# Start-up of the tensor engine: early matmuls on a zeroed tile, and how the first weight and router loads are split and signalled

A Trainium2 kernel in raw Bass, reviewed for correctness before it was run.

## The reference

~~~python
import numpy as np
import jax
import jax.numpy as jnp
def _softmax(x, axis=-1):
    return jax.nn.softmax(x, axis=axis)
def _gelu(x):
    return jax.nn.gelu(x, approximate=True)
def _silu(x):
    return jax.nn.silu(x)
def _sigmoid(x):
    return jax.nn.sigmoid(x)
def _layernorm(x, axis=-1, eps=1e-05):
    m = jnp.mean(x, axis=axis, keepdims=True)
    v = jnp.var(x, axis=axis, keepdims=True)
    return (x - m) / jnp.sqrt(v + eps)
def _scatter_add(tgt, idx, src, axis=0):
    return tgt.at[idx].add(src)
def _segment_sum(src, seg, n):
    return jax.ops.segment_sum(src, seg, n)
kernel_name = 'mk_adaln_ffn_d2_seqx_r8_1b1389'
def setup_inputs(seed: int=0):
    np.random.seed(seed)
    _w = jnp.asarray
    def _rec_inputs():
        import jax
        import jax.numpy as jnp
        _rk = jax.random.key(seed)
        x = -0.0003929 + 0.9999 * jax.random.normal(jax.random.fold_in(_rk, 1), (64, 32, 512), jnp.float32)
        _lenS = 32 - jax.random.randint(jax.random.fold_in(_rk, 7), (64,), 0, max(1, 32 // 4) + 1, jnp.int32)
        _lenS2 = 32 - jax.random.randint(jax.random.fold_in(_rk, 8), (64,), 0, max(1, 32 // 4) + 1, jnp.int32)
        itok_B_8_3872 = jax.random.randint(jax.random.fold_in(_rk, 11), (64,), 8, 3873, jnp.int32)
        itok_B_3_7 = jax.random.randint(jax.random.fold_in(_rk, 12), (64,), 3, 8, jnp.int32)
        return (x, itok_B_8_3872, itok_B_3_7)
    x, itok_B_8_3872, itok_B_3_7 = _rec_inputs()
    def _L0_cond_setup():
        import math
        import jax, jax.numpy as jnp
        import numpy as np
        H, N, B, L = (32, 64, 16, 512)
        DT_MIN, DT_MAX = (0.001, 0.1)
        def _get_kernel(log_dt, C, log_A_real, A_imag, length):
            Cc = C[..., 0] + 1j * C[..., 1]
            dt = jnp.exp(log_dt)
            A = -jnp.exp(log_A_real) + 1j * A_imag
            dtA = A * dt[:, None]
            P = dtA[:, :, None] * jnp.arange(length, dtype=jnp.float32)
            Cs = Cc * (jnp.exp(dtA) - 1.0) / A
            K = 2.0 * jnp.einsum('hn,hnl->hl', Cs, jnp.exp(P)).real
            return K
        key = jax.random.key(seed)
        ks = jax.random.split(key, 6)
        u = jax.random.normal(ks[0], (B, H, L), dtype=jnp.float32)
        length = jax.random.randint(ks[1], (B,), 0, L)
        log_dt = jax.random.uniform(ks[2], (H,), dtype=jnp.float32) * (math.log(DT_MAX) - math.log(DT_MIN)) + math.log(DT_MIN)
        C = jax.random.normal(ks[3], (H, N, 2), dtype=jnp.float32)
        log_A_real = jnp.log(0.5 * jnp.ones((H, N), dtype=jnp.float32))
        A_imag = math.pi * jnp.broadcast_to(jnp.arange(N, dtype=jnp.float32), (H, N))
        D = jax.random.normal(ks[4], (H,), dtype=jnp.float32)
        return {'u': u, 'length': length, 'log_dt': log_dt, 'C': C, 'log_A_real': log_A_real, 'A_imag': A_imag, 'D': D}
    _L0_cond_all = _L0_cond_setup()
    _L0_cond_in = {k: v for k, v in _L0_cond_all.items() if k in ('log_dt', 'C', 'log_A_real', 'A_imag', 'D')}
    del _L0_cond_all
    def _L0_ffn_setup():
        import jax, jax.numpy as jnp
        import numpy as np
        D_MODEL = 512
        D_FF = 1376
        key = jax.random.key(seed)
        k1, k2, k3, k4 = jax.random.split(key, 4)
        x = jax.random.normal(k1, (2, 256, D_MODEL), dtype=jnp.float32)
        W_gate = jax.random.normal(k2, (D_FF, D_MODEL), dtype=jnp.float32) * D_MODEL ** (-0.5)
        W_up = jax.random.normal(k3, (D_FF, D_MODEL), dtype=jnp.float32) * D_MODEL ** (-0.5)
        W_down = jax.random.normal(k4, (D_MODEL, D_FF), dtype=jnp.float32) * D_FF ** (-0.5)
        return {'x': x, 'W_gate': W_gate, 'W_up': W_up, 'W_down': W_down}
    _L0_ffn_all = _L0_ffn_setup()
    _L0_ffn_in = {k: v for k, v in _L0_ffn_all.items() if k in ('W_gate', 'W_up', 'W_down')}
    del _L0_ffn_all
    def _L1_cond_setup():
        import jax, jax.numpy as jnp
        import numpy as np
        MAX_LORAS, OUT, IN = (8, 512, 512)
        B, S = (4, 256)
        key = jax.random.key(seed)
        k1, k2, k3 = jax.random.split(key, 3)
        x = jax.random.normal(k1, (B, S, IN), dtype=jnp.float32)
        weight = jax.random.normal(k2, (MAX_LORAS, OUT, IN), dtype=jnp.float32) * 0.02
        adapter_ids = jax.random.randint(k3, (B,), 0, MAX_LORAS, dtype=jnp.int32)
        return {'x': x, 'weight': weight, 'adapter_ids': adapter_ids}
    _L1_cond_all = _L1_cond_setup()
    _L1_cond_in = {k: v for k, v in _L1_cond_all.items() if k in ('weight',)}
    del _L1_cond_all
    def _L1_ffn_setup():
        import jax, jax.numpy as jnp
        import numpy as np
        R = 16
        LORA_ALPHA = 16
        SCALING = LORA_ALPHA / R
        key = jax.random.key(seed)
        kx, kr, ka = jax.random.split(key, 3)
        B, S, D, DO, E = (4, 256, 512, 512, 8)
        x = jax.random.normal(kx, (B, S, D), dtype=jnp.float32)
        bound_r = 1.0 / np.sqrt(D)
        route_w = jax.random.uniform(kr, (E, D), jnp.float32, -bound_r, bound_r)
        bound_a = 1.0 / np.sqrt(D)
        A = jax.random.uniform(ka, (E, R, D), jnp.float32, -bound_a, bound_a)
        kb = jax.random.fold_in(key, 7)
        Bw = jax.random.normal(kb, (E, DO, R), dtype=jnp.float32) * 0.02
        return {'x': x, 'route_w': route_w, 'A': A, 'Bw': Bw}
    _L1_ffn_all = _L1_ffn_setup()
    _L1_ffn_in = {k: v for k, v in _L1_ffn_all.items() if k in ('route_w', 'A', 'Bw')}
    del _L1_ffn_all
    return {'x': x, 'itok_B_8_3872': itok_B_8_3872, 'itok_B_3_7': itok_B_3_7, 'L0_cond_log_dt': _L0_cond_in['log_dt'], 'L0_cond_C': _L0_cond_in['C'], 'L0_cond_log_A_real': _L0_cond_in['log_A_real'], 'L0_cond_A_imag': _L0_cond_in['A_imag'], 'L0_cond_D': _L0_cond_in['D'], 'L0_ffn_W_gate': _L0_ffn_in['W_gate'], 'L0_ffn_W_up': _L0_ffn_in['W_up'], 'L0_ffn_W_down': _L0_ffn_in['W_down'], 'L1_cond_weight': _L1_cond_in['weight'], 'L1_ffn_route_w': _L1_ffn_in['route_w'], 'L1_ffn_A': _L1_ffn_in['A'], 'L1_ffn_Bw': _L1_ffn_in['Bw']}
def reference(x, itok_B_8_3872, itok_B_3_7, L0_cond_log_dt, L0_cond_C, L0_cond_log_A_real, L0_cond_A_imag, L0_cond_D, L0_ffn_W_gate, L0_ffn_W_up, L0_ffn_W_down, L1_cond_weight, L1_ffn_route_w, L1_ffn_A, L1_ffn_Bw):
    import jax
    import jax.numpy as jnp
    def _L0_cond_ref(u, length, log_dt, C, log_A_real, A_imag, D):
        import math
        import jax, jax.numpy as jnp
        import numpy as np
        H, N, B, L = (32, 64, 16, 512)
        DT_MIN, DT_MAX = (0.001, 0.1)
        def _get_kernel(log_dt, C, log_A_real, A_imag, length):
            Cc = C[..., 0] + 1j * C[..., 1]
            dt = jnp.exp(log_dt)
            A = -jnp.exp(log_A_real) + 1j * A_imag
            dtA = A * dt[:, None]
            P = dtA[:, :, None] * jnp.arange(length, dtype=jnp.float32)
            Cs = Cc * (jnp.exp(dtA) - 1.0) / A
            K = 2.0 * jnp.einsum('hn,hnl->hl', Cs, jnp.exp(P)).real
            return K
        Bq, Hq, Lq = u.shape
        mask = (jnp.arange(Lq) < length[:, None]).astype(u.dtype)
        u_m = u * mask[:, None, :]
        kernel = _get_kernel(log_dt, C, log_A_real, A_imag, Lq)
        n = 2 * Lq
        k_f = jnp.fft.rfft(kernel, n=n)
        u_f = jnp.fft.rfft(u_m, n=n)
        y = jnp.fft.irfft(u_f * k_f, n=n)[..., :Lq]
        y = y + u_m * D[:, None]
        return y * mask[:, None, :]
    def _L0_ffn_ref(x, W_gate, W_up, W_down):
        import jax, jax.numpy as jnp
        import numpy as np
        D_MODEL = 512
        D_FF = 1376
        out_shape = x.shape[:-1] + (W_down.shape[0],)
        xf = x.reshape(-1, x.shape[-1])
        up = jnp.einsum('td,fd->tf', xf, W_up)
        gate = jax.nn.silu(jnp.einsum('td,fd->tf', xf, W_gate))
        h = gate * up
        y = jnp.einsum('tf,df->td', h, W_down)
        return y.reshape(out_shape)
    def _L1_cond_ref(x, weight, adapter_ids):
        import jax, jax.numpy as jnp
        import numpy as np
        MAX_LORAS, OUT, IN = (8, 512, 512)
        B, S = (4, 256)
        w = weight[adapter_ids]
        return jnp.einsum('bsi,boi->bso', x, w)
    def _L1_ffn_ref(x, route_w, A, Bw):
        import jax, jax.numpy as jnp
        import numpy as np
        R = 16
        LORA_ALPHA = 16
        SCALING = LORA_ALPHA / R
        logits = jnp.einsum('bsd,ed->bse', x, route_w)
        topk_v, topk_idx = jax.lax.top_k(logits, 1)
        E = logits.shape[-1]
        route_weight = jax.nn.one_hot(topk_idx[..., 0], E, dtype=logits.dtype) * topk_v
        h = jnp.einsum('bsd,erd->bser', x, A)
        wh = route_weight[..., None] * h
        out = jnp.einsum('bser,eor->bso', wh, Bw) * SCALING
        return out
    x = x + _L0_ffn_ref(_L0_cond_ref(x, itok_B_8_3872, L0_cond_log_dt, L0_cond_C, L0_cond_log_A_real, L0_cond_A_imag, L0_cond_D), L0_ffn_W_gate, L0_ffn_W_up, L0_ffn_W_down)
    x = x + _L1_ffn_ref(_L1_cond_ref(x, L1_cond_weight, itok_B_3_7), L1_ffn_route_w, L1_ffn_A, L1_ffn_Bw)
    return x
_drawn_inputs = setup_inputs
def setup_inputs(seed=0):
    import zlib
    import numpy as np
    out = dict(_drawn_inputs(seed))
    spreads = {'L0_cond_log_A_real': (-0.6931471824645996, 0.2)}
    factors = {}
    for name, (base, spread) in spreads.items():
        noise = np.random.default_rng([zlib.crc32(name.encode()), seed]).standard_normal(out[name].shape)
        drawn = base * np.exp(spread * noise) if base else spread * noise
        out[name] = jnp.asarray(drawn.astype(out[name].dtype))
    for name, factor in factors.items():
        out[name] = (out[name] * factor).astype(out[name].dtype)
    return out
~~~

## The kernel before

This version passed the check below.

Parts that the change does not touch are left out, as marked.

~~~python
from contextlib import ExitStack
import concourse.bass as bass
from concourse import mybir
ALU = mybir.AluOpType
ACT = mybir.ActivationFunctionType
F32 = mybir.dt.float32
F32R = mybir.dt.float32r
I32 = mybir.dt.int32
AX_X = mybir.AxisListType.X
P = 128
B, H, L = 64, 32, 512
N_STATE = 64
D_FF = 1376
E, R = 8, 16
C = L // P
F = -(-D_FF // P)
ER = E * R
Z = E + ER
NA = 16
NB = L // NA
TOK = B * H
TILE = 512
NT = TOK // TILE
BT = TILE // H
G = TILE // P
HALF = TILE // 2
GB = P // H
PAIRS = H // 2
KROW = P + L
K_ID, K_A, K_B, K_L, K_SIGN, K_OFF, K_RANK, K_END = 0, 128, 144, 176, 180, 181, 182, 190
LOG2E = 1.4426950408889634
LN2_HI = 0.693359375
LN2_LO = -2.12194440054690583e-4
FREE = 1
ROUND = 12582912.0
INV_2PI = 0.15915494309189535
TWO_PI = 6.283185
def build(nc, params, consts, d_skip, lens, ids, ut, xt, wgu, wd, we, ra, b2, out):
    ctx = ExitStack()
    with ctx:
        at = [16512]
        def sb(name, shape, dt, off=None):
            size = 4
            for n in shape[1:]:
                size *= n
            if off is None:
                off, at[0] = at[0], at[0] + -(-size // 32) * 32
            return nc.alloc_sbuf_tensor_at(name, shape, dt, offset=off)
        def region(size):
            off, at[0] = at[0], at[0] + size
            return off
        def sem(name):
            return ctx.enter_context(nc.semaphore(name))
        def ps(name):
            return ctx.enter_context(nc.psum_tensor(name, [P, 512], F32))
        r_whi, r_wlo = region(F * 4096), region(F * 4096)
        r_wd, r_uy, r_y = region(F * 2048), region(H * 1024), region(16384)
        r_h, r_wds, r_gt = region(8192), region(8192), region(4096)
        WD_FIRST = 3
        AW_F = 6
        assert E * C * Z * 4 <= (F - AW_F) * 4096
        r_x1, r_mb = region(8192), region(GB * C * Z * 4)
        r_xn = region(6656)
        w_hi = sb("w_hi", [P, F, 2, C, P], F32R, r_whi)
        w_lo = sb("w_lo", [P, F, 2, C, P], F32R, r_wlo)
        wd_raw = sb("wd_raw", [P, F, L], F32, r_wd)
        uy = sb("uy", [P, H, C, B], F32, r_uy)
        y_hi = sb("y_hi", [P, C, TILE], F32R, r_y)
        y_lo = sb("y_lo", [P, C, TILE], F32R, r_y + 8192)
        h_hi = sb("h_hi", [P, 2, TILE], F32R, r_h)
        h_lo = sb("h_lo", [P, 2, TILE], F32R, r_h + 4096)
        wd_hi = sb("wd_hi", [P, 2, L], F32R, r_wds)
        wd_lo = sb("wd_lo", [P, 2, L], F32R, r_wds + 4096)
        gate_sb = sb("gate_sb", [P, TILE], F32, r_gt)
        prod_sb = sb("prod_sb", [P, TILE], F32, r_gt + 2048)
        x1 = sb("x1", [P, C, TILE], F32, r_x1)
        mb = sb("mb", [P, GB, C, Z], F32, r_mb)
        xt_sb = sb("xt_sb", [P, 2, TILE], F32, r_xn)
        wh = sb("wh", [P, 2, ER], F32, r_xn + 4096)
        wht_hi = sb("wht_hi", [P, TILE], F32R, r_xn)
        wht_lo = sb("wht_lo", [P, TILE], F32R, r_xn + 2048)
        b2_hi = sb("b2_hi", [P, L], F32R)
        b2_lo = sb("b2_lo", [P, L], F32R)
        con = sb("con", [P, K_END], F32)
        id_sb = sb("id_sb", [1, B], I32)
        id_row = sb("id_row", [1, B], I32)
        mx = sb("mx", [P, 2, 1], F32)
        best = sb("best", [P, 2, E], F32)
        cand = sb("cand", [P, 2, E], F32)
        first = sb("first", [P, 2, 1], F32)
        chosen = sb("chosen", [P, 2, E], F32)
        rw = sb("rw", [P, 2, E], F32)
        dk_sb = sb("dk_sb", [1, H], F32)
        toep = sb("toep", [P, 4, 2, L], F32, r_y)
        we_sb = sb("we_sb", [P, 4, C, L], F32, r_wlo + 3 * 4096)
        stage = sb("stage", [P, 4, 2 * C * P], F32, r_x1)
        aw_sb = sb("aw_sb", [P, E, C, Z], F32, r_whi + AW_F * 4096)
        ra_sb = sb("ra_sb", [P, C, Z], F32, r_xn)
        phase = sb("phase", [P, 2048], F32, r_wd)
        whole = sb("whole", [P, 2048], F32, r_wd + 8192)
        expo = sb("expo", [P, 1536], F32, r_wd + 16384)
        u_tab = sb("u_tab", [P, H, NA], F32, r_h)
        v_tab = sb("v_tab", [P, H, NB], F32, r_h + 2048)
        q_tab = sb("q_tab", [P, H, NA], F32, r_h + 6144)
        k_sb = sb("k_sb", [NA, H, NB], F32, r_gt)
        par = sb("par", [P, 5, H], F32, r_wds)
        small = sb("small", [P, 40, H], F32, r_wds + 640)
        b2_raw = sb("b2_raw", [P, L], F32, r_wds + 5760)
        len_sb = sb("len_sb", [P, B], I32, r_wds + 7808)
        mask = sb("mask", [P, C, B], F32, r_h + 6144)
        id_neg = small[0:1, 36:38, :].rearrange("p a h -> p (a h)")
        id_fit = small[0:1, 38:40, :].rearrange("p a h -> p (a h)")
        mb_end = sb("mb_end", [P, G - 1, GB, C, Z], F32, r_uy)
        xt_end = sb("xt_end", [P, 2, TILE], F32, r_uy + (G - 1) * GB * C * Z * 4)
        assert at[0] <= nc.sbuf_top
        zero = sb("zero", [H, P], F32, r_mb + GB * C * Z * 4 - 512)
        ident = con[:, K_ID:K_ID + P]
        gate_ps, up_ps = ps("gate_ps"), ps("up_ps")
        down_ps = [ps(f"down_ps{c}") for c in range(C)]
        s_ps, z_ps = ps("s_ps"), ps("z_ps")
        aw_ps = [[gate_ps, up_ps], [s_ps, z_ps]]
        k_ps = down_ps[0:2]
        k_dram = nc.dram_tensor("k_dram", [H, KROW], F32)
        aw_dram = nc.dram_tensor("aw_dram", [P, E * C * Z], F32)
        par_in, con_in, b2_in, wd_in = sem("par_in"), sem("con_in"), sem("b2_in"), [sem(f"wd_in{i}") for i in range(2)]
        start_in = [sem(f"start_in{i}") for i in range(2)]
        rows_in = sem("rows_in")
        we_part = [sem(f"we_part{i}") for i in range(C)]
        we_in = [sem(f"we_in{i}") for i in range(4)]
        ut_in = sem("ut_in")
        toep_in = [sem(f"toep_in{i}") for i in range(4)]
        stage_in = [sem(f"stage_in{i}") for i in range(4)]
        xt_in = [sem(f"xt_in{i}") for i in range(2)]
        xt_end_in = sem("xt_end_in")
        mb_in = [sem(f"mb_in{i}") for i in range(GB)]
        out_done, last_out = [sem(f"out_done{c}") for c in range(C)], sem("last_out")
        k_out, aw_out = sem("k_out"), sem("aw_out")
        s4d, s4d_em, sin_done, expo_done, exp_done = sem("s4d"), sem("s4d_em"), sem("sin_done"), sem("expo_done"), sem("exp_done")
        s4d_at = {}
        u_done, v_done = sem("u_done"), sem("v_done")
        k_done, k_ready, mask_done, ids_done = sem("k_done"), sem("k_ready"), sem("mask_done"), sem("ids_done")
        aw_done, aw_copied = sem("aw_done"), sem("aw_copied")
        conv_done, y_done = sem("conv_done"), sem("y_done")
        whi_done, wlo_done = sem("whi_done"), sem("wlo_done")
        yhi_done, ylo_done = sem("yhi_done"), sem("ylo_done")
        gate_done, up_done, down_done = sem("gate_done"), sem("up_done"), sem("down_done")
        silu_done, prod_done = sem("silu_done"), sem("prod_done")
        hhi_done, hlo_done, wdhi_done, wdlo_done = sem("hhi_done"), sem("hlo_done"), sem("wdhi_done"), sem("wdlo_done")
        x1_done = sem("x1_done")
        z_done, wh_done, wht_ps, wht_done = sem("z_done"), sem("wh_done"), sem("wht_ps"), sem("wht_done")
        whtlo_done, b2hi_done, b2lo_done, end_down = sem("whtlo_done"), sem("b2hi_done"), sem("b2lo_done"), sem("end_down")
        o_done, out_ready, route = sem("o_done"), sem("out_ready"), sem("route")
        def over(i, n):
            return small[:, i, :].unsqueeze(2).to_broadcast([P, H, n])
        def index(k, n):
            return con[:, k:k + n].unsqueeze(1).to_broadcast([P, H, n])
        def tab(t, at_, n):
            return t[:, at_:at_ + H * n].rearrange("p (h n) -> p h n", n=n)
        Z_SLOTS, ROUTE_SLOTS, WHT_SLOTS, SPLIT_SLOT, OUT_SLOTS = (1, 2, 3, 4), (2, 4), (3, 5), 5, (6, 7, 8, 9)
        END_ORDER = [("down", 0, 0), ("down", 0, 1), ("x1", 0, 0), ("x1", 0, 1), ("down", 1, 0), ("down", 1, 1), ("x1", 1, 0), ("z", 0, 0), ("z", 0, 1),
                     ("x1", 1, 1), ("route", 0, 0), ("z", 1, 0), ("z", 1, 1), ("wht", 0, 0), ("route", 1, 0),
                     ("out", 0, 0), ("out", 0, 1), ("wht", 1, 0), ("out", 1, 0), ("out", 1, 1)]
        def end_bank(a, k):
            return down_ps[2 * a + k]
        block = ctx.enter_context(nc.Block())
        @block.sync
        def _(sp):
            for k in range(2):
                half = slice(k * C // 2, (k + 1) * C // 2)
                sp.dma_start(ra_sb[:, half, :], ra[:, half]).then_inc(start_in[k], 16)
                sp.dma_start(we_sb[:, 0, half, 0:P], we[0][:, half, 0:P]).then_inc(start_in[k], 16)
            sp.dma_start(par[:, :, :], params).then_inc(par_in, 16)
            for k in range(1, C):
                sp.dma_start(we_sb[:, 0, :, k * P:(k + 1) * P], we[0][:, :, k * P:(k + 1) * P]).then_inc(we_part[k], 16)
            sp.dma_start(con[:, :], consts).then_inc(con_in, 16)
            for e in range(1, 4):
                sp.dma_start(we_sb[:, e, :, :], we[e]).then_inc(we_in[e], 16)
            sp.dma_start(dk_sb[:, :], d_skip).then_inc(rows_in, 16)
            sp.dma_start(len_sb[:, :], lens).then_inc(rows_in, 16)
            sp.dma_start(id_sb[:, :], ids).then_inc(rows_in, 16)
            def load_u(q):
                if q:
                    sp.wait_ge(ut_in, 16 * q)
                sp.dma_start(uy[:, 8 * q:8 * q + 8, :, :], ut[:, 8 * q:8 * q + 8]).then_inc(ut_in, 16)
            def load_we(e):
                sp.wait_ge(aw_done, e - 3)
                sp.dma_start(we_sb[:, e % 4, :, :], we[e]).then_inc(we_in[e % 4], 16)
            load_we(4)
            load_we(5)
            load_we(6)
            load_u(0)
            sp.wait_ge(k_ready, 2)
            sp.dma_start(k_dram[:, 0:P], zero[:, :]).then_inc(k_out, 16)
            sp.dma_start(k_dram[:, P:KROW].rearrange("h (a b) -> a h b", a=NA), k_sb[:, :, :]).then_inc(k_out, 16)
            sp.wait_ge(k_out, 32)
            def load_toep(pair):
                if pair >= 4:
                    sp.wait_ge(conv_done, pair - 3)
                sp.dma_start(toep[:, pair % 4, :, :],
                             bass.AP(k_dram, pair * 2 * KROW + 1, [[1, P], [KROW, 2], [1, L]])).then_inc(toep_in[pair % 4], 16)
            def load_w(f):
                if f >= 4:
                    sp.wait_ge(whi_done, f - 3)
                    sp.wait_ge(wlo_done, f - 3)
                sp.dma_start(stage[:, f % 4, :], wgu[f]).then_inc(stage_in[f % 4], 16)
            for pair in range(4):
                load_toep(pair)
            load_u(1)
            for pair in range(4, PAIRS):
                load_toep(pair)
                if pair in (5, 9):
                    load_u(pair // 4 + 1)
                if pair == 13:
                    load_w(0)
            sp.dma_start(b2_raw[:, :], b2).then_inc(b2_in, 16)
            load_w(1)
            load_we(7)
            load_w(2)
            load_w(3)
            sp.dma_start(wd_raw[:, 0:WD_FIRST, :], wd[:, 0:WD_FIRST]).then_inc(wd_in[0], 16)
            load_w(4)
            sp.dma_start(wd_raw[:, WD_FIRST:F, :], wd[:, WD_FIRST:F]).then_inc(wd_in[1], 16)
            load_w(5)
            sp.wait_ge(aw_copied, E)
            sp.dma_start(aw_dram[:, :], aw_sb[:, :, :, :].rearrange("p e c z -> p (e c z)")).then_inc(aw_out, 16)
# ... lines 226 to 276 left out
        def dve_layer1(dve, f, m):
            if f in ROUTE_SLOTS:
                dve_route(dve, m, ROUTE_SLOTS.index(f), z_ps)
            if f == SPLIT_SLOT:
                dve.wait_ge(wht_done, m + 1)
                dve.wait_ge(o_done, m * C + FREE)
                dve.tensor_tensor(wht_lo[:, :], s_ps[:, :], wht_hi[:, :].bitcast(F32), ALU.subtract).then_inc(whtlo_done, 1)
            if f in OUT_SLOTS:
                c = OUT_SLOTS.index(f)
                dve.wait_ge(o_done, m * C + (c + 1 + FREE))
                dve.tensor_tensor(x1[:, c, :], [z_ps, s_ps][c % 2][:, :], x1[:, c, :], ALU.add).then_inc(out_ready, 1)
        def dve_end(dve, step, a, k):
            m = NT - 1
            tok, ds = slice(a * HALF, (a + 1) * HALF), slice(2 * k, 2 * k + 2)
            bank = end_bank(a, k)[:, :].rearrange("p (c t) -> p c t", c=2)
            if step == "x1":
# ... lines 293 to 303 left out
            if step == "wht":
                dve.wait_ge(wht_done, m + a + 1)
                dve.wait_ge(o_done, m * C + FREE)
                dve.tensor_tensor(wht_lo[:, tok], [s_ps, z_ps][a][:, tok], wht_hi[:, tok].bitcast(F32), ALU.subtract).then_inc(whtlo_done, 1)
            if step == "out":
                dve.wait_ge(o_done, m * C + 2 * a + k + 1 + FREE)
# ... lines 310 to 320 left out
        def dve_tile(dve, t, first_tile):
            for f in range(F):
                n = t * F + f
                dve.wait_ge(silu_done, n + 1)
                dve.wait_ge(up_done, n + 1)
                if not (first_tile and f == 0):
                    dve.wait_ge(hhi_done, n)
                    dve.wait_ge(hlo_done, n)
# ... lines 329 to 332 left out
                dve.tensor_tensor(h_lo[:, f % 2, :], prod_sb[:, :], h_hi[:, f % 2, :].bitcast(F32), ALU.subtract).then_inc(hlo_done, 1)
                if first_tile and f + 2 < F:
                    dve_split_w(dve, f + 2)
                if not first_tile:
                    dve_layer1(dve, f, t - 1)
        def dve_x1(dve, t, c):
            dve.wait_ge(down_done, t * F + F)
            dve.wait_ge(xt_in[c % 2], t * (8 * C) + 16 * (c // 2 + 1))
            if not (isinstance(t, int) and t == 0):
                dve.wait_ge(out_done[c], t * 16)
            dve.tensor_tensor(x1[:, c, :], down_ps[c][:, :], xt_sb[:, c % 2, :], ALU.add).then_inc(x1_done, 1)
        def dve_s4d(dve):
# ... lines 345 to 351 left out
            def S(i, w=1):
                return small[:, i:i + w, :]
            def tt(chain, o, a, b, op, wait=True):
                if wait:
                    seen(chain)
                step(chain, dve.tensor_tensor(o, a, b, op))
            def ts(chain, o, a, s1, s2, op0, op1=ALU.bypass):
                seen(chain)
                step(chain, dve.tensor_scalar(o, a, s1, s2, op0, op1) if s2 is not None else dve.tensor_scalar(o, a, s1, None, op0))
            def stt(chain, o, a, s, b, op0, op1, wait=True):
                flat = "p a h -> p (a h)"
                if wait:
# ... lines 364 to 366 left out
            def exp_parts(ch, x, c, t, k, p, s):
# ... lines 368 to 385 left out
                yield
            dve.wait_ge(par_in, 16)
            for _ in exp_parts(s4d, par[:, 0:2, :], S(14, 2), S(0, 2), S(2, 2), S(4, 2), S(6, 2)):
                pass
            stt(s4d, S(4, 2), S(4, 2), 1.0, S(6, 2), ALU.add, ALU.mult)
            dt, ar, ai = S(4), S(5), par[:, 2:3, :]
            al, w_ = S(8), S(9)
            stt(s4d, al, ar, -1.0, dt, ALU.mult, ALU.mult)
# ... lines 394 to 396 left out
            def side():
# ... lines 398 to 410 left out
                step(s4d_em, dve.reciprocal(S(28), S(28)))
                step(s4d_em, dve.tensor_scalar(par[:, 4:5, :], par[:, 4:5, :], con[:, K_SIGN:K_SIGN + 1], None, ALU.mult))
                yield
            em_steps = side()
# ... lines 415 to 430 left out
            em_step()
            ts(s4d, S(11), S(10), ROUND, ROUND, ALU.add, ALU.subtract)
            em_step()
            tt(s4d, S(15), S(10), S(11), ALU.subtract)
            em_step()
            dve.wait_ge(con_in, 16)
            tt(s4d, tab(phase, 1024, NB), over(16, NB), index(K_B, NB), ALU.mult)
            em_step()
            tt(s4d, tab(phase, 0, NA), over(15, NA), index(K_A, NA), ALU.mult, wait=False)
            em_step()
            ts(s4d, phase[:, 512:1024], phase[:, 0:512], 0.25, None, ALU.add)
            em_step()
            ts(s4d, phase[:, 1024:2048], phase[:, 1024:2048], con[:, K_OFF:K_OFF + 1], None, ALU.add)
            em_step()
            ts(s4d, whole[:, :], phase[:, :], ROUND, ROUND, ALU.add, ALU.subtract)
            em_step()
            tt(s4d, phase[:, :], phase[:, :], whole[:, :], ALU.subtract)
            s4d_at["turns"] = count[s4d]
            for _ in em_steps:
                pass
            seen(s4d_em)
            em, pair = S(24), "p a h -> p (a h)"
            dve.wait_ge(sin_done, 2)
            siny, cosy, sinh = S(18), S(19), S(20)
            tt(s4d, S(26), em, cosy, ALU.mult, wait=False)
            tt(s4d, S(30), sinh, sinh, ALU.mult, wait=False)
            stt(s4d, S(27), em, 1.0, siny, ALU.add, ALU.mult, wait=False)
            stt(s4d, S(26), S(30), -2.0, S(26), ALU.mult, ALU.add)
            def twice(i, w=1):
                return (small[:, i, :] if isinstance(i, int) else i).unsqueeze(1).to_broadcast([P, 2, H])
            tt(s4d, S(30, 2), S(26, 2), twice(5), ALU.mult)
            tt(s4d, S(32, 2), S(26, 2), twice(par[:, 2, :]), ALU.mult, wait=False)
            tt(s4d, S(34), S(33), S(30), ALU.subtract)
            tt(s4d, S(35), S(31), S(32), ALU.add, wait=False)
            tt(s4d, S(34, 2), S(34, 2), twice(28), ALU.mult)
            tt(s4d, S(30, 2), S(34, 2), twice(par[:, 3, :]), ALU.mult)
            tt(s4d, S(32, 2), S(34, 2), twice(par[:, 4, :]), ALU.mult, wait=False)
            tt(s4d, S(26), S(30), S(33), ALU.add)
            tt(s4d, S(27), S(31), S(32), ALU.subtract, wait=False)
            dve.wait_ge(sin_done, 3)
            tt(s4d, u_tab[:, :, :], tab(phase, 512, NA), over(26, NA), ALU.mult)
            tt(s4d, q_tab[:, :, :], tab(phase, 0, NA), over(27, NA), ALU.mult, wait=False)
            tt(s4d, u_tab[:, :, :], u_tab[:, :, :], q_tab[:, :, :], ALU.add)
            dve.wait_ge(exp_done, 1)
            seen(s4d)
            dve.tensor_tensor(u_tab[:, :, :], u_tab[:, :, :], tab(expo, 0, NA), ALU.mult).then_inc(u_done, 1)
        @block.vector
        def _(dve):
            dve.sem_inc(wh_done, FREE)
            dve.sem_inc(out_ready, FREE)
            dve_s4d(dve)
            dve.wait_ge(rows_in, 48)
            for i in range(C):
                last = dve.tensor_scalar(mask[:, i, :], len_sb[:, :], con[:, K_L + i:K_L + i + 1], None, ALU.is_gt)
            last.then_inc(mask_done, 1)
            dve.tensor_scalar(id_neg, id_sb[:, :], 0.0, float(E), ALU.is_lt, ALU.mult).then_inc(mask_done, 1)
            dve.wait_ge(mask_done, 2)
            dve.tensor_tensor(id_fit, id_sb[:, :], id_neg, ALU.add).then_inc(mask_done, 1)
            dve.wait_ge(mask_done, 3)
            dve.tensor_scalar(id_row[:, :], id_fit, 0.0, float(E - 1), ALU.max, ALU.min).then_inc(ids_done, 1)
            dve.memset(zero[:, :], 0.0).then_inc(k_ready, 1)
            dve.wait_ge(k_done, 1)
            for i in range(2):
                last = dve.tensor_copy(k_sb[:, i * (H // 2):(i + 1) * (H // 2), :].rearrange("a h b -> a (h b)"), k_ps[i][0:NA, :])
            last.then_inc(mask_done, 1)
            dve.wait_ge(mask_done, 4)
            dve.tensor_tensor(k_sb[0:1, :, 0], k_sb[0:1, :, 0], dk_sb[:, :], ALU.add).then_inc(k_ready, 1)
            def mask_y(pair, s):
                dve.wait_ge(conv_done, pair + 1)
                dve.tensor_tensor(uy[:, bass.ds(pair * 2, 2), :, :].rearrange("p h c b -> p h (c b)"),
                                  down_ps[s][:, :].rearrange("p (h k) -> p h k", h=2),
                                  mask[:, :, :].rearrange("p c b -> p (c b)").unsqueeze(1).to_broadcast([P, 2, C * B]),
                                  ALU.mult).then_inc(y_done, 1)
            with dve.Fori(0, PAIRS // 4 - 1) as i:
                for s in range(4):
                    mask_y(i * 4 + s, s)
            dve_split_w(dve, 0)
            mask_y(PAIRS - 4, 0)
            dve.wait_ge(b2hi_done, 1)
            dve.tensor_tensor(b2_lo[:, :], b2_raw[:, :], b2_hi[:, :].bitcast(F32), ALU.subtract).then_inc(b2lo_done, 1)
            mask_y(PAIRS - 3, 1)
            dve_split_w(dve, 1)
            mask_y(PAIRS - 2, 2)
            mask_y(PAIRS - 1, 3)
            dve.wait_ge(y_done, PAIRS)
            dve_split_y(dve, 0)
            dve_tile(dve, 0, True)
            dve_split_y(dve, 1)
            for c in range(C):
                dve_x1(dve, 0, c)
            with dve.Fori(1, NT - 1) as t:
                dve_tile(dve, t, False)
                dve_split_y(dve, t + 1)
                for c in range(C):
                    dve_x1(dve, t, c)
            dve_tile(dve, NT - 1, False)
            for step, a, k in END_ORDER:
                dve_end(dve, step, a, k)
        def act_wht(act, m, count, bank, tok):
            act.wait_ge(wht_ps, count + FREE)
            act.wait_ge(o_done, m * C + FREE)
# ... lines 532 to 541 left out
        def act_tile(act, t, first_tile):
            for f in range(F):
                n = t * F + f
                act.wait_ge(gate_done, n + 1)
                if not (first_tile and f == 0):
                    act.wait_ge(prod_done, n)
                act.activation(gate_sb[:, :], gate_ps[:, :], ACT.Silu).then_inc(silu_done, 1)
                if first_tile and f + 2 < F:
                    act_split_w(act, f + 2)
                if first_tile and f in (0, WD_FIRST):
                    act.wait_ge(wd_in[f // WD_FIRST], 16)
                if not (first_tile and f < 2):
                    act.wait_ge(down_done, n - 1 if f else n)
                act.activation(wd_hi[:, f % 2, :], wd_raw[:, f, :], ACT.Copy).then_inc(wdhi_done, 1)
                act.wait_ge(prod_done, n + 1)
                act.activation(h_hi[:, f % 2, :], prod_sb[:, :], ACT.Copy).then_inc(hhi_done, 1)
                if f == SPLIT_SLOT and not first_tile:
                    act_wht(act, t - 1, t * 2, s_ps, slice(0, TILE))
        @block.scalar
        def _(act):
# ... lines 562 to 579 left out
            act_split_w(act, 0)
            act.wait_ge(b2_in, 16)
            act.activation(b2_hi[:, :], b2_raw[:, :], ACT.Copy).then_inc(b2hi_done, 1)
            act_split_w(act, 1)
# ... lines 584 to 587 left out
            def next_y(t):
                act.wait_ge(up_done, t * F + F)
                act_split_y(act, t + 1)
            act_tile(act, 0, True)
            next_y(0)
            with act.Fori(1, NT - 1) as t:
# ... lines 594 to 596 left out
            for a in range(2):
                act_wht(act, NT - 1, (NT - 1) * 2 + a + 1, [s_ps, z_ps][a], slice(a * HALF, (a + 1) * HALF))
        @block.gpsimd
        def _(pool):
            pool.wait_ge(con_in, 16)
            pool.wait_ge(s4d, s4d_at["exponent"])
            pool.tensor_tensor(tab(expo, 0, NA), over(13, NA), index(K_A, NA), ALU.mult).then_inc(expo_done, 1)
# ... lines 604 to 614 left out
            END = TOK // P - G
# ... lines 616 to 627 left out
        def pe_z(pe, n, g, bank, mb_in_sb, chunks):
# ... lines 629 to 631 left out
            for c in chunks:
                for j in range(GB):
                    tok = g * P + H * j
                    last = pe.matmul(bank[H * j:H * j + H, (g % 2) * 256:(g % 2) * 256 + Z], x1[:, c, tok:tok + H], mb_in_sb[:, j, c, :],
                                     start=(g % 2 == 0 and c == 0), stop=(c == C - 1), tile_position=(0, H * j), skip_group_check=True)
            return last
        def pe_wht(pe, count, p, bank):
# ... lines 639 to 643 left out
        def pe_out(pe, c, out_ps, tok, start):
            d = slice(c * P, (c + 1) * P)
            pe.matmul(out_ps, b2_hi[:, d], wht_hi[:, tok], start=start, stop=False, skip_group_check=True)
            pe.matmul(out_ps, b2_hi[:, d], wht_lo[:, tok], start=False, stop=False, skip_group_check=True)
            return pe.matmul(out_ps, b2_lo[:, d], wht_hi[:, tok], start=False, stop=True, skip_group_check=True)
        def pe_layer1(pe, f, m):
            if f in Z_SLOTS:
# ... lines 651 to 654 left out
                if g == 2:
                    pe.wait_ge(wh_done, m * 2 + (1 + FREE))
                pe_z(pe, m * G + g, g, z_ps, mb, range(C)).then_inc(z_done, 1)
            if f in WHT_SLOTS:
                p = WHT_SLOTS.index(f)
                pe_wht(pe, m * 2 + (p + 1), p, s_ps)
            if f in OUT_SLOTS:
# ... lines 662 to 665 left out
                if c >= 2:
                    pe.wait_ge(out_ready, m * C + (c - 1 + FREE))
                pe_out(pe, c, [z_ps, s_ps][c % 2][:, :], slice(0, TILE), True).then_inc(o_done, 1)
        def pe_end(pe, step, a, k):
            m = NT - 1
            tok = slice(a * HALF, (a + 1) * HALF)
            if step == "down":
                pe_down_half(pe, NT * F - 1, F - 1, a, k).then_inc(end_down, 1)
# ... lines 674 to 682 left out
            if step == "wht":
                pe.wait_ge(out_ready, m * C + FREE)
                pe_wht(pe, m * 2 + a + 1, a, [s_ps, z_ps][a])
            if step == "out":
                if k == 0:
# ... lines 688 to 701 left out
        def pe_down_chunk(pe, f, c, sums, tok, start):
            d = slice(c * P, (c + 1) * P)
            pe.matmul(sums, wd_hi[:, f % 2, d], h_hi[:, f % 2, tok], start=start, stop=False, skip_group_check=True)
            pe.matmul(sums, wd_hi[:, f % 2, d], h_lo[:, f % 2, tok], start=False, stop=False, skip_group_check=True)
            return pe.matmul(sums, wd_lo[:, f % 2, d], h_hi[:, f % 2, tok], start=False, stop=(f == F - 1), skip_group_check=True)
        def pe_down_half(pe, n, f, a, k):
            pe.wait_ge(wdlo_done, n + 1)
            pe.wait_ge(hlo_done, n + 1)
            for i in range(2):
                last = pe_down_chunk(pe, f, 2 * k + i, end_bank(a, k)[:, i * HALF:(i + 1) * HALF], slice(a * HALF, (a + 1) * HALF),
                                     f == 0 and i == 0)
            return last
        def pe_down(pe, n, f, last_tile):
            pe.wait_ge(wdlo_done, n + 1)
            pe.wait_ge(hlo_done, n + 1)
            for i in range(C):
                if last_tile:
                    last = pe_down_half(pe, n, f, i // 2, i % 2)
                else:
                    last = pe_down_chunk(pe, f, i, down_ps[i][:, :], slice(0, TILE), f == 0)
            last.then_inc(down_done, 1)
        def pe_tile(pe, t, first_tile, last_tile=False):
            for f in range(F):
                n = t * F + f
                if first_tile:
                    pe.wait_ge(whi_done, f + 1)
                    pe.wait_ge(wlo_done, f + 1)
                if not (first_tile and f == 0):
                    pe.wait_ge(silu_done, n)
                pe_gate_up(pe, gate_ps, f, 0, t * C if f == 0 else None).then_inc(gate_done, 1)
                if not (first_tile and f == 0):
                    pe.wait_ge(prod_done, n)
                pe_gate_up(pe, up_ps, f, 1).then_inc(up_done, 1)
                if f == 1 and not first_tile:
                    pe.wait_ge(x1_done, t * C)
                if f:
                    pe_down(pe, n - 1, f - 1, last_tile)
                if not first_tile:
                    pe_layer1(pe, f, t - 1)
            if not last_tile:
                pe_down(pe, t * F + (F - 1), F - 1, False)
        @block.tensor
        def _(pe):
            pe.sem_inc(wht_ps, FREE)
            pe.sem_inc(o_done, FREE)
            def aw(e):
                if e:
                    pe.wait_ge(we_in[e % 4], 16 * (e // 4 + (e % 4 > 0)))
                if e >= 2:
                    pe.wait_ge(aw_copied, e - 1)
                for ic in range(C):
                    if e == 0 and ic:
                        pe.wait_ge(we_part[ic], 16)
                    for oc in range(C):
                        if e == 0 and ic == 0 and oc % 2 == 0:
                            pe.wait_ge(start_in[oc // 2], 32)
                        last = pe.matmul(aw_ps[e % 2][ic // 2][:, (ic % 2) * Z:(ic % 2 + 1) * Z], we_sb[:, e % 4, oc, ic * P:(ic + 1) * P],
                                         ra_sb[:, oc, :], start=(oc == 0), stop=(oc == C - 1))
                last.then_inc(aw_done, 1)
            for e in range(5):
                aw(e)
            pe.wait_ge(u_done, 1)
            pe.wait_ge(v_done, 1)
            for h in range(H):
                bank = k_ps[h // (H // 2)]
                col = (h % (H // 2)) * NB
                last = pe.matmul(bank[0:NA, col:col + NB], u_tab[:, h, :], v_tab[:, h, :], start=True, stop=True)
            last.then_inc(k_done, 1)
            aw(5)
            aw(6)
            pe.wait_ge(ut_in, 16)
            pe.wait_ge(k_ready, 2)
            def conv(pair, s, peeled):
                pe.wait_ge(toep_in[s], (pair - s) * 4 + 16)
                if not peeled:
                    pe.wait_ge(y_done, pair - 3)
                for k in range(2):
                    for d in range(C):
                        last = pe.matmul(down_ps[s][:, k * C * B + d * B:(k + 1) * C * B], toep[:, s, k, d * P:(d + 1) * P],
                                         uy[:, bass.ds(pair * 2 + k, 1), 0:C - d, :].rearrange("p h c b -> p (h c b)"),
                                         start=(k == 0 and d == 0), stop=(d == C - 1), skip_group_check=True)
                last.then_inc(conv_done, 1)
            for s in range(4):
                conv(s, s, True)
            with pe.Fori(1, PAIRS // 4) as i:
                pe.wait_ge(ut_in, i * 16 + 16)
                for s in range(4):
                    conv(i * 4 + s, s, False)
            aw(7)
            pe_tile(pe, 0, True)
            with pe.Fori(1, NT - 1) as t:
                pe_tile(pe, t, False)
            pe.wait_ge(b2lo_done, 1)
            pe_tile(pe, NT - 1, False, last_tile=True)
            for step, a, k in END_ORDER:
                pe_end(pe, step, a, k)
def kernel(**inputs):
    import numpy as np
    import concourse.bacc as bacc
    from concourse.bass_utils import run_bass_kernel_spmd
    def a(name):
        return np.asarray(inputs[name])
    x = a("x")
    ut = x.reshape(B, H, C, P)[:, :, :, ::-1].transpose(3, 1, 2, 0)
    xt = x.reshape(NT, TILE, C, P).transpose(0, 2, 3, 1).reshape(NT * C, P, TILE)
    def pad(w):
        return np.pad(w, ((0, F * P - D_FF), (0, 0)))
    wgu = np.stack([pad(a(n)).reshape(F, P, C, P).transpose(0, 3, 2, 1) for n in ("L0_ffn_W_gate", "L0_ffn_W_up")], 2)
    wd = pad(a("L0_ffn_W_down").T).reshape(F, P, L).transpose(1, 0, 2)
    we = a("L1_cond_weight").reshape(E, C, P, L).transpose(0, 2, 1, 3)
    ra = np.concatenate([a("L1_ffn_route_w"), a("L1_ffn_A").reshape(ER, L)]).T.reshape(C, P, Z).transpose(1, 0, 2)
    b2 = a("L1_ffn_Bw").transpose(0, 2, 1).reshape(ER, L)
    re, im = a("L0_cond_C")[..., 0].T, a("L0_cond_C")[..., 1].T
    def twice(m):
        return np.concatenate([m, m])
    params = np.stack([np.broadcast_to(a("L0_cond_log_dt"), (P, H)), twice(a("L0_cond_log_A_real").T), twice(a("L0_cond_A_imag").T),
                       np.concatenate([re, im]), np.concatenate([im, re])], 1)
    consts = np.zeros((P, K_END), np.float32)
# ... lines 820 to 826 left out
    arrays = {
        "params": params, "consts": consts, "d_skip": a("L0_cond_D").reshape(1, H),
        "lens": np.broadcast_to(a("itok_B_8_3872"), (P, B)), "ids": a("itok_B_3_7").reshape(1, B),
        "ut": ut, "xt": xt, "wgu": wgu.reshape(F, P, 2 * C * P), "wd": wd, "we": we, "ra": ra, "b2": b2,
    }
    nc = bacc.Bacc("TRN2", target_bir_lowering=False, num_devices=1)
    arrays = {k: np.ascontiguousarray(v) for k, v in arrays.items()}
    aps = {k: nc.dram_tensor(k, v.shape, mybir.dt.from_np(v.dtype), kind="ExternalInput").ap() for k, v in arrays.items()}
    out = nc.dram_tensor("out", (NT * C, P, TILE), F32, kind="ExternalOutput").ap()
# ... lines 836 to 839 left out
~~~

## The change

The tensor engine sits idle at the start while the first loads arrive, so its clock is still low when the adapter products begin. The change has the vector engine zero a small SBUF tile and the tensor engine run six matmuls on it into a PSUM bank that is not yet in use, filling the wait with activity. The opening loads are also simplified. The router and A matrix comes in as one transfer with its own semaphore, and each column block of adapter 0 comes in as one transfer signalled on its own `we_part` entry.

~~~diff
--- before.py
+++ after.py
@@ -31,8 +31,9 @@
 LOG2E = 1.4426950408889634
 LN2_HI = 0.693359375
 LN2_LO = -2.12194440054690583e-4
 FREE = 1
+WARM = 6
 ROUND = 12582912.0
 INV_2PI = 0.15915494309189535
 TWO_PI = 6.283185
 def build(nc, params, consts, d_skip, lens, ids, ut, xt, wgu, wd, we, ra, b2, out):
@@ -107,8 +108,9 @@
         small = sb("small", [P, 40, H], F32, r_wds + 640)
         b2_raw = sb("b2_raw", [P, L], F32, r_wds + 5760)
         len_sb = sb("len_sb", [P, B], I32, r_wds + 7808)
         mask = sb("mask", [P, C, B], F32, r_h + 6144)
+        idle_sb = sb("idle_sb", [P, P], F32, r_mb)
         id_neg = small[0:1, 36:38, :].rearrange("p a h -> p (a h)")
         id_fit = small[0:1, 38:40, :].rearrange("p a h -> p (a h)")
         mb_end = sb("mb_end", [P, G - 1, GB, C, Z], F32, r_uy)
         xt_end = sb("xt_end", [P, 2, TILE], F32, r_uy + (G - 1) * GB * C * Z * 4)
@@ -121,11 +123,10 @@
         aw_ps = [[gate_ps, up_ps], [s_ps, z_ps]]
         k_ps = down_ps[0:2]
         k_dram = nc.dram_tensor("k_dram", [H, KROW], F32)
         aw_dram = nc.dram_tensor("aw_dram", [P, E * C * Z], F32)
-        par_in, con_in, b2_in, wd_in = sem("par_in"), sem("con_in"), sem("b2_in"), [sem(f"wd_in{i}") for i in range(2)]
-        start_in = [sem(f"start_in{i}") for i in range(2)]
-        rows_in = sem("rows_in")
+        par_in, con_in, ra_in, b2_in, wd_in = sem("par_in"), sem("con_in"), sem("ra_in"), sem("b2_in"), [sem(f"wd_in{i}") for i in range(2)]
+        rows_in, zeros_done = sem("rows_in"), sem("zeros_done")
         we_part = [sem(f"we_part{i}") for i in range(C)]
         we_in = [sem(f"we_in{i}") for i in range(4)]
         ut_in = sem("ut_in")
         toep_in = [sem(f"toep_in{i}") for i in range(4)]
@@ -164,15 +165,13 @@
             return down_ps[2 * a + k]
         block = ctx.enter_context(nc.Block())
         @block.sync
         def _(sp):
-            for k in range(2):
-                half = slice(k * C // 2, (k + 1) * C // 2)
-                sp.dma_start(ra_sb[:, half, :], ra[:, half]).then_inc(start_in[k], 16)
-                sp.dma_start(we_sb[:, 0, half, 0:P], we[0][:, half, 0:P]).then_inc(start_in[k], 16)
-            sp.dma_start(par[:, :, :], params).then_inc(par_in, 16)
-            for k in range(1, C):
+            sp.dma_start(ra_sb[:, :, :], ra).then_inc(ra_in, 16)
+            for k in range(C):
                 sp.dma_start(we_sb[:, 0, :, k * P:(k + 1) * P], we[0][:, :, k * P:(k + 1) * P]).then_inc(we_part[k], 16)
+                if k == 0:
+                    sp.dma_start(par[:, :, :], params).then_inc(par_in, 16)
             sp.dma_start(con[:, :], consts).then_inc(con_in, 16)
             for e in range(1, 4):
                 sp.dma_start(we_sb[:, e, :, :], we[e]).then_inc(we_in[e], 16)
             sp.dma_start(dk_sb[:, :], d_skip).then_inc(rows_in, 16)
@@ -477,8 +476,9 @@
         @block.vector
         def _(dve):
             dve.sem_inc(wh_done, FREE)
             dve.sem_inc(out_ready, FREE)
+            dve.memset(idle_sb[:, :], 0.0).then_inc(zeros_done, 1)
             dve_s4d(dve)
             dve.wait_ge(rows_in, 48)
             for i in range(C):
                 last = dve.tensor_scalar(mask[:, i, :], len_sb[:, :], con[:, K_L + i:K_L + i + 1], None, ALU.is_gt)
@@ -749,16 +749,18 @@
                     pe.wait_ge(we_in[e % 4], 16 * (e // 4 + (e % 4 > 0)))
                 if e >= 2:
                     pe.wait_ge(aw_copied, e - 1)
                 for ic in range(C):
-                    if e == 0 and ic:
+                    if e == 0:
                         pe.wait_ge(we_part[ic], 16)
                     for oc in range(C):
-                        if e == 0 and ic == 0 and oc % 2 == 0:
-                            pe.wait_ge(start_in[oc // 2], 32)
                         last = pe.matmul(aw_ps[e % 2][ic // 2][:, (ic % 2) * Z:(ic % 2 + 1) * Z], we_sb[:, e % 4, oc, ic * P:(ic + 1) * P],
                                          ra_sb[:, oc, :], start=(oc == 0), stop=(oc == C - 1))
                 last.then_inc(aw_done, 1)
+            pe.wait_ge(zeros_done, 1)
+            for _ in range(WARM):
+                pe.matmul(z_ps[:, 0:P], idle_sb[:, :], idle_sb[:, :], start=True, stop=True)
+            pe.wait_ge(ra_in, 16)
             for e in range(5):
                 aw(e)
             pe.wait_ge(u_done, 1)
             pe.wait_ge(v_done, 1)
~~~

## The check

The check is the build for the chip, then a run in the instruction-level simulator with its race detector on. The run must end, and the outputs must be finite and agree with the reference within bounds. The ways it can end:

A. it passes
B. a data race: two accesses to the same memory (SBUF, PSUM or DRAM) that nothing orders, a PSUM bank conflict among them
C. a semaphore race: a wait that different increments can meet, or an increment or clear that is not ordered with a wait and can change what the wait sees
D. deadlock or hang: instructions wait on each other for ever, whether the build finds the cycle, the simulator stops, or the run times out
E. NaN or inf turns up in an output or on the way
F. wrong values: finite, but they differ from the reference by more than the check allows
G. a read of memory that was never written or still holds another tile's data, or an access out of bounds
H. the build refuses the kernel: no space, an operand or instruction that the hardware rules do not allow, or a check of the builder such as low-precision accumulation
I. the chip stops the program with an error

## The review, before the run

**SBUF under `idle_sb` (least trusted place).** The tile takes 512 bytes per partition at `r_mb`.
- Three other tensors lie in that region. `mb` starts at `r_mb`. `zero` starts at `r_mb + 8704 - 512`, which is `r_mb + 8192`. `stage` starts at `r_x1` and is 16384 bytes long.
- `r_x1` is 8192 bytes, so stage slot 2 starts exactly at `r_mb` and covers `idle_sb`. `zero` does not overlap it.
- Slot 2 is first written by `load_w(2)`. By then the SP queue has passed `load_we(4)` to `load_we(7)`, whose `sp.wait_ge(aw_done, e - 3)` reaches 4.
- `aw_done` is raised by the last matmul of each `aw(e)`, issued after the warm matmuls on the same engine. The Trainium skill's TensorE page says matmuls complete in program order, so the reads of `idle_sb` are finished.
- The memset is ordered before that DMA by `zeros_done` to PE, then `aw_done` to SP.
- The old code already relies on a group's last increment when it reloads `we_sb` slots.
- `mb` overlays stage slot 2, so its loads already had to follow that slot's use. They therefore follow `idle_sb` too.

**Memset to matmul.** `dve.memset(idle_sb[:, :], 0.0).then_inc(zeros_done, 1)` covers all 128 by 128 elements. PE waits `zeros_done >= 1`. There is one increment and one wait, and the memset waits on nothing, so no cycle arises. It precedes `dve_s4d` and does not touch that routine's chain counts.

**PSUM `z_ps`.** Six matmuls write columns 0 to 127 with `start=True, stop=True`.
- The next writer is `aw(1)` at `ic` 2 and 3, on the same engine, with `start=(oc == 0)`. It clears the bits and overwrites, so no warm result is added in.
- No group is left open, so the absence of `skip_group_check` is harmless.
- Readers of this bank come only after `aw_done`, so no other engine is in the bank during warm-up.
- Repeated PE writes to one address are in program order, as in every accumulation chain here.

**`ra_sb`.** One DMA of `[P, C, Z]` raises `ra_in` to 16, and PE waits for 16 before any `aw`. All eight adapters follow on the same queue. The later reuse of `r_xn` by `xt_sb` is still ordered through PE and `aw_done`, as with the old semaphores.

**`we_sb` slot 0.** The loop now runs `k` from 0 to 3, each load carrying all four `oc` chunks of 128 columns and adding 16 to `we_part[k]`. PE waits `we_part[ic] >= 16` for every `ic` when `e == 0`. `we_part` has `C` entries, so index 0 exists. Each semaphore has one increment source and one wait. The four loads tile the 512 columns exactly.

**Slots 1 to 3 and later adapters.** The `we_in[e % 4]` formula is untouched: `e=4` waits 16 on `we_in[0]`, and `e=5` waits 32 on `we_in[1]`. Adapter 0 never incremented `we_in[0]`, and still does not.

**Parameters.** `par` is loaded after block 0 and still adds 16 to `par_in`. Only its place in the queue has moved.

**Legality.** Operands are F32 like the other `aw` matmuls, with K = 128, M = 128, N = 128. The output is 512 bytes of one bank. Using one tile as both stationary and moving operand is only two reads. Two semaphores are removed and two added, and no new SBUF space is taken.

**Leftovers.** The shown uses of `start_in` are all removed. The omitted lines are not expected to name it, since it served only SP and PE.

**Numerics.** The products are zeros and are never read. Every useful matmul keeps its operands and accumulation order.

Chances: A 94, B 2, C 0.5, D 0.5, E 0.5, F 0.5, G 0.5, H 1, I 0.5.

Forecast: A

## The result

The version passed the check.

## Why

No run with a part left out is shown. The evidence is the pass of this version and of the one before. The slips named below are not run.

**The tile under the warm-up.** `idle_sb` occupies `r_mb` to `r_mb + 512`.
- `stage` starts at `r_x1`, has slots of 4096 bytes, and `r_mb = r_x1 + 8192`. Slot 2 therefore starts on the same byte.
- `zero` starts at `r_mb + 8704 - 512 = r_mb + 8192`, clear of `idle_sb`.
- The first DMA over the tile among the printed lines is `load_w(2)`. Before it on the same queue stands `load_we(7)`, which waits `aw_done >= 4`.
- Each `aw_done` increment sits on a matmul that PE issues after the six warm ones. The chain is memset, `zeros_done`, warm matmuls, `aw_done`, SP, DMA.

Had the tile been placed at `r_xn`, the memset would have met the opening `ra_sb` load with nothing between them, which is a data race. At `r_wd` it would have lain under `phase`, which DVE writes with no printed wait on the warm matmuls.

**Memset before the matmuls.** `pe.wait_ge(zeros_done, 1)` is met only by `dve.memset(idle_sb[:, :], 0.0).then_inc(zeros_done, 1)`. The memset waits for nothing and comes before `dve_s4d`. Without the wait, PE would race the memset and could read bytes never written, which the simulator holds as NaN.

**The PSUM bank.** The warm matmuls write `z_ps[:, 0:P]`. PE's next use of that bank is `aw(1)`, because `aw_ps[1]` is `[s_ps, z_ps]`, and `ic` 2 and 3 go to `z_ps`. Both are PE writes in program order. Each group there opens with `start=(oc == 0)`, which overwrites, so nothing of the warm-up enters a sum. The products are zeros in any case.

**The split of the first loads.** The old loop signalled column block 0 through `start_in`, and `we_part[0]` had no source.
- The new loop `for k in range(C):` gives every `we_part[k]` exactly one increment of 16.
- The guard became `if e == 0:`, so `ic = 0` waits as well.
- Keeping the old guard `if e == 0 and ic:` would have let PE read block 0 during its DMA. Keeping `range(1, C)` with the new guard would have left PE waiting for ever on `we_part[0]`.

`ra_sb` is now one DMA with 16 on `ra_in`, and PE waits for 16 once before the first `aw`.

**What did not move.** `we_in` keeps its counts: adapter 0 never used slot 0's semaphore, so `e = 4` still waits for 16. `par_in` still gets one increment of 16.

**Not settled.** Whether the warm-up saves time is not shown. By the Trainium skill's page "TensorE: Matmul & The Clock Gate", the clock rises after about 3.4 µs of activity. Its cold gap for bf16 at N = 128 is about 107 ns, so six such matmuls would last about 0.64 µs. These are F32, for which no rate is shown. The lines that read `aw_ps` and load `mb` and `xt_sb` are left out, so their ordering rests on the pass.

## On a chip

The pass does not show that the six matmuls release the clock gate or shorten the run; no profile is shown. The ordering rests on semaphores in the code and on in-order PSUM writes by TensorE, which the Trainium skill's page "PSUM — Partial Sum Buffer" states, so nothing shown suggests a different result on a chip; a chip run is not shown.

## The review in hindsight

The forecast was right. The deciding step was working out the addresses: `r_x1` is 8192 bytes, so "stage slot 2 starts exactly at `r_mb` and covers `idle_sb`". The review then followed the DMA back through `aw_done` to PE and the memset. Stopping at the name `mb` would have missed the earliest printed DMA over those bytes.

It also matched every `we_part` entry with one increment and one wait, including index 0, which had no source before.

Three statements went beyond the printed code. "Readers of this bank come only after `aw_done`", the order of the `mb` loads and the ordering of `xt_sb` depend on omitted lines. The review marked `start_in` as an expectation about omitted lines, but not these three. The pass is consistent with them, though it does not show which semaphores give the order, and none changed the forecast.

## What to carry to other kernels

When scratch is placed at an existing region's offset, compute its byte range against every tensor whose range reaches it, including ones that start in the region before. For each other access to those bytes, by DMA or engine, name the chain that orders it before the scratch write or after the last scratch read. When loads are merged or split, recount each semaphore: which increments meet each wait and what they add up to, with the loop range and the guard changed together. For dummy matmuls in a PSUM bank, check that no accumulation group is open there, that no other engine accesses the bank meanwhile or still needs its data, and that the next group there opens with a start flag.
